# A change to a kernel

A Trainium2 kernel in raw Bass. Each change is traced through the code before it is run; then its result is given, and at the end why.

## The inputs

From the reference program:

~~~python
kernel_name = 'mk_xattn_ffn_d1_seqx_r4_e6dd6f'
~~~

The reference program's inputs, by name, type and shape:

~~~text
x: float32 [32, 128, 512]
ctx_2048: float32 [32, 128, 512]
mask_Bx1xSxS_fk0: float32 [32, 1, 128, 128]
L0_xattn_Wq: float32 [512, 512]
L0_xattn_Wk: float32 [512, 512]
L0_xattn_Wv: float32 [512, 512]
L0_xattn_Wo: float32 [512, 512]
L0_xattn_gate: float32 [1, 32, 1, 1]
L0_ffn_router_w: float32 [8, 512]
L0_ffn_w1: float32 [8, 704, 512]
L0_ffn_w2: float32 [8, 512, 352]
~~~

## The kernel

This version passes the check below. Parts that the changes do not touch are left out, as marked.

~~~python
from contextlib import ExitStack
import numpy as np
import concourse.bass as bass
from concourse import mybir
F32, F32R, F16 = mybir.dt.float32, mybir.dt.float32r, mybir.dt.float16
BF16, I32, U32 = mybir.dt.bfloat16, mybir.dt.int32, mybir.dt.uint32
ALU, ACT, AX = mybir.AluOpType, mybir.ActivationFunctionType, mybir.AxisListType
P = 128
NB = 32
T = NB * P
D = 512
NC_ = D // P
NH = 32
# ... lines 14 to 28 left out
OCTETS = NH // 8
RING = 5
HALVES = ((0, 0), (1, 1), (1, 0), (0, 1))
class Batch:
    def __init__(self, it, off, unroll=2):
        self.it, self.off, self.unroll = it, off, unroll
        self.n = unroll * it + off
        self.par = off % 2
# ... lines 37 to 41 left out
    def __init__(self, sem, per=1):
        self.sem, self.per = sem, per
    def at(self, batch, k=None):
        value = self.per * batch.n + (self.per if k is None else k)
        return max(value, 0) if isinstance(value, int) else value
class ListRows:
    def __init__(self, sem):
        self.sem = sem
    def at(self, batch):
        return 32 * batch.n + 16 * NE
# ... lines 52 to 56 left out
    def at(self, batch):
        value = 16 * batch.use(len(self.sems)) + 16
        return max(value, 0) if isinstance(value, int) else value
def attention_phase(nc, ctx, dram, keep):
# ... lines 61 to 64 left out
    def ev(name, per=1):
        return Event(keep["semaphores"].enter_context(nc.semaphore(name)), per)
# ... lines 67 to 71 left out
    iot, slot, tiles, ends, ex, begin, valid, at, exi, ati = keep["slots"]
    wts = keep["qkv"] + [sb("w_o", [P, NC_, 2, D], F16)]
    wq, wk, wv, wo = wts
    identr = sb("identr", [P, P], F32R)
# ... lines 76 to 81 left out
    xin = sb("xin", [P, 2, D], F32)
    xres = sb("xres", [P, 2, D], F32)
    cin = sb("cin", [P, D], F32)
    msk = sb("msk", [P, 2, P], F32)
    mskp = sb("mskp", [P, 2, 2, P], F32R)
    stat = sb("stat", [P, 2, 8], F32)
    mv = sb("mv", [P, 2, 4], F32)
    mhalf = sb("mhalf", [P, 1], F32)
    xcs = sb("xcs", [P, 2, D], F16)
    xT = sb("xT", [P, 2, NC_, P], F16)
    cT = sb("cT", [P, 2, NC_, P], F16)
    t1 = sb("t1", [P, D], F32)
    t2 = sb("t2", [P, D], F32)
    t3 = sb("t3", [P, D], F32)
    identf = t3[:, 0:P]
    qs = sb("qs", [P, NH, 4, HD], F16)
    ks = sb("ks", [P, NH, 4, HD], F16)
    aks = sb("aks", [P, NH, 4, HD], F16)
    qkk = sb("qkk", [P, RING, 3, 4, P], F16)
    vv = sb("vv", [P, 2, 2, NH, VW], F32)
    mx = sb("mx", [P, 4, PAIRS], F32)
    mr = sb("mr", [P, 4, PAIRS], F32)
    mp = sb("mp", [P, 2, P], BF16)
    mT = sb("mT", [P, 2, P], BF16)
    pr = sb("pr", [P, 2, 4, P], F32)
    avT = sb("avT", [P, 4, P], F32)
    rc = sb("rc", [P, 2, 8], F32)
    part2 = sb("part2", [P, 2, 8, HD], F32)
    on = sb("on", [P, D], F32)
    nat = sb("nat", [P, D], F32)
    oT = sb("oT", [P, 2, NC_, P], F16)
    x2 = sb("x2", [P, D], F32)
    ohs = sb("ohs", [P, 2, D], F16)
    hT = sb("hT", [P, 2, NC_, P], F16)
    rwf = sb("rwf", [P, NC_, NE], F32)
    rw = sb("rw", [P, NC_, 2, NE], F16)
    lg = sb("lg", [P, NE], F32)
    top = sb("top", [P, 8], F32)
    key = sb("key", [P, 2, NE], F32)
    lowest = sb("lowest", [P, 2], F32)
    gap = sb("gap", [P, 4], F32)
    w2nd = sb("w2nd", [P, 1], F32)
    iota8 = sb("iota8", [P, NE], F32)
    ebase = sb("ebase", [P, NE], F32)
    oh = sb("oh", [P, 2, NE], F32)
    sel = sb("sel", [P, NE], BF16)
    unsel = sb("unsel", [P, NE], F32)
    wsel = sb("wsel", [P, NE], F32)
    tok = sb("tok", [P, 2], F32)
    chosen = sb("chosen", [P, 2, NE], F32)
    place = sb("place", [P, 2], F32)
    pos = sb("pos", [P, NE], F32)
    posi = sb("posi", [P, NE], I32)
    row = sb("row", [P, NE, 2], F32)
    st = [ps(f"st{k}", [P, 4, P], F32) for k in range(2)]
    av = [ps(f"av{k}", [P, 4, P], F32) for k in range(2)]
    ma = [ps(f"ma{k}", [P, 512], F32) for k in range(2)]
    md = [ps(f"md{k}", [P, 512], F32) for k in range(2)]
    sm = [bank[:, :].rearrange("p (a n) -> p a n", a=4) for bank in md]
    def half(bank):
        return bank[:, :].bitcast(F16).rearrange("p (a n) -> p a n", a=8)
    x_in, c_in, m_in, w_in = ld("x_in", 2), ld("c_in", 1), ld("m_in", 2), ld("w_in", 1)
    xr_in = ld("xr_in", 2)
    out_st, h2_st = ld("out_st", 1), ld("h2_st", 1)
    list_st, list_held, list_pad = ListRows(ev("list_st").sem), ev("list_held"), ld("list_pad", 1)
    pad_on, pad_c = ev("pad_on"), ev("pad_c")
    const_in, wt_in = ld("const_in", 1), [ld(f"wt_in{k}", 1) for k in range(4)]
    pool_c, dve_c, act_c = ev("pool_c"), ev("dve_c"), ev("act_c")
    iot_d = ev("iot_d")
    wt_hi, wt_lo = ev("wt_hi"), ev("wt_lo")
    x_part = ev("x_part", 2)
    x_ve, x_rs, x_n = (ev(n) for n in ("x_ve", "x_rs", "x_n"))
    x_hi, x_lo, x_tp, x_T = ev("x_hi"), ev("x_lo"), ev("x_tp"), ev("x_T")
    c_hi, c_lo = ev("c_hi"), ev("c_lo")
    ak_p, av_p, q_p, k_p, v_p = (ev(n) for n in ("ak_p", "av_p", "q_p", "k_p", "v_p"))
    ak_hi, ak_lo, av_v, v_v = ev("ak_hi"), ev("ak_lo"), ev("av_v"), ev("v_v")
    q_t1, q_t2, q_r, q_hi, q_lo = (ev(n) for n in ("q_t1", "q_t2", "q_r", "q_hi", "q_lo"))
    k_t1, k_t2, k_r, k_hi, k_lo = (ev(n) for n in ("k_t1", "k_t2", "k_r", "k_hi", "k_lo"))
    m_hi, m_lo = ev("m_hi"), ev("m_lo")
    w_hi, w_lo = ev("w_hi"), ev("w_lo")
# ... lines 162 to 167 stand in the diff
    v_T, v_back = ev("v_T", 4), ev("v_back", 4)
    n_rc, n_rg, n_o2 = (ev(n, 4) for n in ("n_rc", "n_rg", "n_o2"))
    tg_r = sb("tg_r", [P, OCTETS, 2, 4], F32)
    o_hi, o_lo, o_tp, o_T, o_p, x_2 = (ev(n) for n in ("o_hi", "o_lo", "o_tp", "o_T", "o_p", "x_2"))
    h_part = ev("h_part", 2)
    h_ve, h_rs, h_n, h_hi, h_lo = (ev(n) for n in ("h_ve", "h_rs", "h_n", "h_hi", "h_lo"))
    h_tp, h_T, r_p, r_lg = (ev(n) for n in ("h_tp", "h_T", "r_p", "r_lg"))
    r_pick = ev("r_pick", 10)
    r_gap, r_ex, r_weigh = ev("r_gap"), ev("r_ex"), ev("r_weigh", 3)
    r_sel, r_wsel, r_row = (ev(n) for n in ("r_sel", "r_wsel", "r_row"))
    f_p, f_c, f_pos, f_cnt, f_step = ev("f_p"), ev("f_c"), ev("f_pos"), ev("f_cnt"), ev("f_step", 4)
    block = ctx.enter_context(nc.Block())
    A0 = Batch(0, 0)
    def whole(n):
        return isinstance(n.n, int) and n.n == 0
    def walk(eng, step, first, last):
        def near(b, lacks):
            step(b, *(None if d in lacks else b.shift(d) for d in (-2, -1, 1, 2)))
        first(Batch(0, 0))
        for n in range(NB):
            b = Batch(0, n)
            near(b, [d for d in (-2, -1, 1, 2) if not 0 <= n + d < NB])
        last(Batch(0, NB - 1))
    def place_of(n, o):
        k = OCTETS * n.n + o
        return k % RING, Batch(0, (k - RING) // OCTETS), (k - RING) % OCTETS
    def heads(t):
        return t[:, :].rearrange("p (h d) -> p h d", d=HD)
    def twice(t):
        return heads(t).unsqueeze(2).to_broadcast([P, NH, 2, HD])
    def slice_of(n, part):
        return w1s[:, bass.ds(n.n, 1), part, :].rearrange("p a n -> p (a n)")
    def m_bank():
        return md[0][:, :].bitcast(BF16)[:, 0:2 * P].rearrange(
            "p (a n) -> p a n", a=2)
    @block.sync
    def _(sp):
        def load_x(n):
            source = dram["x"](n)
            sp.wait_ge(x_n.sem, x_n.at(n.shift(-2)))
            sp.dma_start(xin[:, n.par, :], source).then_inc(x_in.sem(n), 16)
        def load_residual(n):
            source = dram["x"](n)
            sp.wait_ge(x_2.sem, x_2.at(n.shift(-2)))
            sp.dma_start(xres[:, n.par, :], source).then_inc(xr_in.sem(n), 16)
        def load_c(n):
            source = dram["ctx"](n)
            sp.wait_ge(c_lo.sem, c_lo.at(n.shift(-1)))
            sp.dma_start(cin[:, :], source).then_inc(c_in.sem(n), 16)
        def load_m(n):
            source = dram["mask"](n)
            sp.wait_ge(m_lo.sem, m_lo.at(n.shift(-2)))
            for bank_read in s_max:
                sp.wait_ge(bank_read.sem, bank_read.at(n.shift(-2)))
            sp.dma_start(msk[:, n.par, :], source).then_inc(m_in.sem(n), 16)
        def load_w(n):
            source = dram["w1"](n)
            sp.wait_ge(w_lo.sem, w_lo.at(n.shift(-1)))
            sp.dma_start(wst[:, :], source).then_inc(w_in.sem(n), 16)
        def store(n):
            out, h2 = dram["out"](n), dram["h2"](n)
            sp.wait_ge(x_2.sem, x_2.at(n))
            sp.dma_start(out, x2[:, :]).then_inc(out_st.sem(n), 16)
            sp.wait_ge(h_lo.sem, h_lo.at(n))
            sp.wait_ge(h_hi.sem, h_hi.at(n))
            sp.dma_start(h2, ohs[:, :, :].rearrange("p a n -> p (a n)")).then_inc(h2_st.sem(n), 16)
        for k, n in enumerate((0, 1, 2, 3)):
            stage = keep["stage"](n)
            sp.dma_start(stage, dram["w"][n]).then_inc(wt_in[n].sems[0], 16)
            if k == 0:
                load_c(A0)
                load_x(A0)
                load_m(A0)
                sp.dma_start(rope[:, :, :], dram["rope"]).then_inc(const_in.sems[0], 16)
                sp.dma_start(tg[:, :], dram["gate"].to_broadcast([P, NH])).then_inc(const_in.sems[0], 16)
                sp.dma_start(rwf[:, :, :], dram["router"]).then_inc(const_in.sems[0], 16)
        load_w(A0)
        sp.wait_ge(pad_on.sem, 1)
        sp.dma_start(dram["lists"].rearrange("(k q) n -> k (q n)", k=P), on[:, :]).then_inc(list_pad.sem(A0), 16)
        load_x(A0.shift(1))
# ... lines 248 to 269 left out
    def _(pool):
# ... lines 271 to 341 left out
        def paths_added(n, o):
            gate = tg_r[:, o, :, :].rearrange("p r j -> p (r j)").unsqueeze(2).to_broadcast([P, 8, HD])
# ... lines 344 to 391 left out
    def _(act):
# ... lines 393 to 401 left out
        act.activation(tg_r[:, :, :, :], tg[:, :].rearrange("p (o j r) -> p o r j", o=OCTETS, r=2),
# ... lines 403 to 419 left out
        def adapter_values(n):
            act.wait_ge(av_p.sem, av_p.at(n))
            act.wait_ge(av_pe.sem, av_pe.at(n.shift(-2)))
            act.activation(vv[:, n.par, 1, :, 0:HD], heads(ma[1]), ACT.Copy, scale=1 / WS).then_inc(av_v.sem, 1)
        def mask_hi(n):
            act.wait_ge(m_in.sem(n), m_in.at(n))
            act.wait_ge(t_pe.sem, t_pe.at(n.shift(-2)))
            act.activation(mskp[:, n.par, 0, :], msk[:, n.par, :], ACT.Copy).then_inc(m_hi.sem, 1)
# ... lines 428 to 435 left out
        def own_values(n):
            act.wait_ge(v_p.sem, v_p.at(n))
            act.wait_ge(av_pe.sem, av_pe.at(n.shift(-2)))
            act.activation(vv[:, n.par, 0, :, 0:HD], heads(ma[0]), ACT.Copy, scale=1 / WS).then_inc(v_v.sem, 1)
# ... lines 440 to 446 left out
        def exps(n, u):
# ... lines 448 to 450 left out
            act.activation(pr[:, r, :, :], st[r][:, :, :], ACT.Exp).then_inc(p_ex.sem, 1)
# ... lines 452 to 566 left out
    def _(dve):
# ... lines 568 to 571 left out
        def mask_lo(n):
            dve.wait_ge(m_hi.sem, m_hi.at(n))
            dve.tensor_tensor(mskp[:, n.par, 1, :], msk[:, n.par, :], mskp[:, n.par, 0, :].bitcast(F32),
                              ALU.subtract).then_inc(m_lo.sem, 1)
# ... lines 576 to 578 left out
        def stats_x(n):
            dve.wait_ge(x_in.sem(n), x_in.at(n))
            dve.bn_stats(stat[:, 0, 0:6], xin[:, n.par, :]).then_inc(x_part.sem, 1)
# ... lines 582 to 586 left out
        def norm_x(n):
# ... lines 588 to 590 left out
            dve.tensor_scalar(nat[:, :], xin[:, n.par, :], mv[:, 0, 0:1], mv[:, 0, 3:4], ALU.subtract,
# ... lines 592 to 594 left out
        for bank in av:
            dve.memset(bank[:, :, :], 0.0)
        dve.tensor_copy(ident16[:, :], identf).then_inc(dve_c.sem, 1)
        dve.tensor_copy(identr[:, :], identf).then_inc(dve_c.sem, 1)
# ... lines 599 to 619 left out
        def rotate(n, tab, bank, t, proj, e1, e2, free):
            dve.wait_ge(proj.sem, proj.at(n))
            free()
            cos = rope[:, tab, :].unsqueeze(1).to_broadcast([P, NH, HD])
            dve.tensor_tensor(heads(t), heads(bank), cos, ALU.mult).then_inc(e1.sem, 1)
            for j in range(2):
                a, z = slice(8 * j, 8 * j + 8), slice(8 - 8 * j, 16 - 8 * j)
                sin = rope[:, tab + 1, a].unsqueeze(1).to_broadcast([P, NH, HD // 2])
# ... lines 628 to 641 left out
        def maxima(n, t):
            for k in range(2 * (t % 2), 2 * (t % 2) + 2):
                (path, r), o = HALVES[k], t // 2
                dve.wait_ge(s_pe[r].sem, s_pe[r].at(n, 2 * o + k // 2 + 1))
                if path == 0:
                    dve.tensor_tensor(sm[r][:, :, :], sm[r][:, :, :],
                                      msk[:, n.par, :].unsqueeze(1).to_broadcast([P, 4, P]),
                                      ALU.add).then_inc(s_mask.sem, 1)
                    dve.wait_ge(s_mask.sem, s_mask.at(n, 2 * o + r + 1))
                dve.tensor_reduce(mx[:, 2 * path + r, 4 * o:4 * o + 4], sm[r][:, :, :], AX.X,
                                  ALU.max).then_inc(s_max[r].sem, 1)
        def neg_max(n, b=None):
# ... lines 654 to 656 left out
            rows = mp[:, :, :].rearrange("q a (r k p) -> q (a r) k p", r=2, k=4)
            p3 = [rows[:, :, k, :] for k in range(3)]
# ... lines 659 to 672 left out
        def normal(n, o):
# ... lines 674 to 679 left out
            dve.tensor_tensor(part2[:, :, :, :], bank[:, :, :, 0:HD],
                              rc[:, :, :].unsqueeze(3).to_broadcast([P, 2, 8, HD]), ALU.mult).then_inc(n_o2.sem, 1)
# ... lines 682 to 684 left out
        def residual(n):
# ... lines 686 to 688 left out
            dve.scalar_tensor_tensor(out=x2[:, :], in0=md[1][:, :], scalar=1 / WS, in1=xres[:, n.par, :],
# ... lines 690 to 738 left out
        def router_weights(n):
            dve.wait_ge(r_ex.sem, r_ex.at(n))
            dve.tensor_scalar(gap[:, 2:3], gap[:, 1:2], 1.0, None, ALU.add).then_inc(r_weigh.sem, 1)
            if whole(n):
# ... lines 743 to 747 left out
                dve.tensor_copy(row[:, :, :].bitcast(I32)[:, :, 0], tok[:, 0:1].to_broadcast([P, NE]))
# ... lines 749 to 752 left out
            else:
                dve.wait_ge(list_st.sem, list_st.at(n.shift(-1)))
                dve.tensor_copy(row[:, 0:2, :].bitcast(I32)[:, :, 0],
                                tok[:, 0:1].to_broadcast([P, 2])).then_inc(r_weigh.sem, 1)
# ... lines 757 to 760 left out
        def router_rows(n):
# ... lines 762 to 770 left out
            else:
                dve.tensor_tensor(pos[:, :], pos[:, :], ebase[:, :], ALU.add).then_inc(f_step.sem, 1)
                dve.wait_ge(f_step.sem, f_step.at(n, 1))
                dve.tensor_tensor(chosen[:, :, :], oh[:, :, :], pos[:, :].unsqueeze(1).to_broadcast([P, 2, NE]),
# ... lines 775 to 851 left out
        def experts_slots():
# ... lines 853 to 864 left out
            table(dve.tensor_copy(steps[:, 1:NE, :], steps[:, 0:1, :].to_broadcast([P, NE - 1, T // P])))
            table(dve.tensor_tensor(steps[:, :, :], count[:, :].unsqueeze(2).to_broadcast([P, NE, T // P]),
# ... lines 867 to 869 left out
            table(dve.tensor_tensor(past[:, :, :], ends[:, :].unsqueeze(1).to_broadcast([P, SLOTS, NE]),
                                    slot[:, :].unsqueeze(2).to_broadcast([P, SLOTS, NE]), ALU.is_le))
            table(dve.tensor_tensor(past2[:, :, :], past[:, :, :],
                                    tiles[:, :].unsqueeze(1).to_broadcast([P, SLOTS, NE]), ALU.mult))
            table(dve.tensor_reduce(ex[:, :], past[:, :, :], AX.X, ALU.add))
            table(dve.tensor_reduce(begin[:, :], past2[:, :, :], AX.X, ALU.add))
            table(dve.tensor_scalar(valid[:, :], ex[:, :], float(NE), None, ALU.is_lt))
            table(dve.tensor_tensor(ex[:, :], ex[:, :], valid[:, :], ALU.mult))
            table(dve.tensor_tensor(at[:, :], slot[:, :], begin[:, :], ALU.subtract))
            table(dve.scalar_tensor_tensor(out=at[:, :], in0=ex[:, :], scalar=float(T // P), in1=at[:, :],
                                           op0=ALU.mult, op1=ALU.add))
            table(dve.tensor_copy(exi[:, :], ex[:, :]))
            table(dve.tensor_tensor(ati[:, :], at[:, :], valid[:, :], ALU.mult))
            assert made[0] == TAB
        walk(dve, step, first, last)
    @block.tensor
    def _(pe):
        def transposes(bank, src):
            for part in range(2):
                for c in range(NC_):
                    i = pe.transpose(half(bank)[:, part * NC_ + c, :], src[:, part, c * P:(c + 1) * P], ident16[:, :])
            return i
        def project(bank, xt, w, cols=D):
            for n in range(len(TERMS) * NC_):
                (a, z), c = TERMS[n // NC_], n % NC_
                i = pe.matmul(bank[:, 0:cols], xt[:, a, c, :], w[:, c, z, :], start=(n == 0), stop=(n == 11))
            return i
        def wait_weight(k):
            pe.wait_ge(wt_lo.sem, k)
        def x_turn(n):
            pe.wait_ge(x_hi.sem, x_hi.at(n))
            pe.wait_ge(x_lo.sem, x_lo.at(n))
            pe.wait_ge(v_v.sem, v_v.at(n.shift(-1)))
            transposes(ma[0], xcs).then_inc(x_tp.sem, 1)
        def q(n):
            pe.wait_ge(x_T.sem, x_T.at(n))
            project(ma[0], xT, wq).then_inc(q_p.sem, 1)
        def k(n):
            pe.wait_ge(av_v.sem, av_v.at(n.shift(-1)))
            project(ma[1], xT, wk).then_inc(k_p.sem, 1)
        def ak(n):
            pe.wait_ge(c_hi.sem, c_hi.at(n))
            pe.wait_ge(c_lo.sem, c_lo.at(n))
            pe.wait_ge(k_t1.sem, k_t1.at(n))
            pe.wait_ge(k_t2.sem, k_t2.at(n))
            project(ma[1], cT, wk).then_inc(ak_p.sem, 1)
        def v(n):
            pe.wait_ge(stk_o.sem, stk_o.at(n, GROUPS - 1))
            project(ma[0], xT, wv).then_inc(v_p.sem, 1)
        def avp(n):
            pe.wait_ge(stk_o.sem, stk_o.at(n))
            project(ma[1], cT, wv).then_inc(av_p.sem, 1)
        def turn_pairs(src, bank, at, p0, count):
            for p in range(count):
                pair = src[:, 2 * (p0 + p):2 * (p0 + p) + 2, :, :].rearrange("q h a d -> q (h a d)")
                i = pe.transpose(half(bank)[:, at + p, :], pair, ident16[:, :])
            return i
        def stack(n, g):
            if g == 0:
                pe.wait_ge(q_lo.sem, q_lo.at(n))
                pe.wait_ge(k_lo.sem, k_lo.at(n))
                pe.wait_ge(ak_lo.sem, ak_lo.at(n))
                pe.wait_ge(f_cnt.sem, f_cnt.at(n.shift(-3)))
            if g >= 2:
                pe.wait_ge(stk_o.sem, stk_o.at(n, g - 1))
            turn_pairs(qs, ma[g % 2], 0, 2 * g, 2)
            turn_pairs(ks, ma[g % 2], 2, 2 * g, 2)
            turn_pairs(aks, ma[g % 2], 4, 2 * g, 2).then_inc(stk_t.sem, 1)
        def half_scores(n, o, k):
            path, r = HALVES[k]
            slot, rows = place_of(n, o)[0], slice(64 * r, 64 * r + 64)
            pe.wait_ge(stk_o.sem, stk_o.at(n, 2 * o + 2))
            pe.wait_ge(s_max[r].sem, s_max[r].at(n, 2 * o + k // 2))
            if o == 0 and k < 2:
                pe.wait_ge(r_lg.sem, r_lg.at(n.shift(-2)))
            for j in range(4):
                i = pe.matmul(sm[r][:, j, :], qkk[rows, slot, 0, j, :], qkk[rows, slot, 1 + path, j, :],
                              start=True, stop=True)
            i.then_inc(s_pe[r].sem, 1)
        def scores(n, t):
            for k in range(2):
                half_scores(n, t // 2, 2 * (t % 2) + k)
        def max_turn(n):
            pe.wait_ge(mp3.sem, mp3.at(n))
# ... lines 954 to 974 stand in the diff
                    pe.matmul(st[r][:, j, :], qkk[rows, slot, 1 + path, j, :], qkk[rows, slot, 0, j, :],
                              start=(path == 1 and j == 0), stop=False, skip_group_check=True)
            for j in range(4):
                for r in range(2):
                    rows, p = slice(64 * r, 64 * r + 64), 4 * o + j
                    i = pe.matmul(st[r][:, j, :], hsel[rows, p:p + 1].to_broadcast([64, P]), mT[rows, path, :],
                                  start=False, stop=(j == 3), skip_group_check=True)
                    if j == 3:
                        i.then_inc(t_pe.sem, 1)
        def values(n, u):
            o, path, r = u // 4, u // 2 % 2, u % 2
            pe.wait_ge(p_ex.sem, p_ex.at(n, u + 1))
            if u == 0:
                pe.wait_ge(av_v.sem, av_v.at(n))
                pe.wait_ge(v_v.sem, v_v.at(n))
            if u % 4 == 0:
                pe.wait_ge(n_o2.sem, n_o2.at(n, u // 4 - 1))
            for j in range(4):
                i = pe.matmul(av[o % 2][VC * j:VC * j + VW, 2 * path + r, :], vv[:, n.par, path, 8 * o + 2 * j + r, :],
                              pr[:, r, j, :], start=True, stop=True)
            i.then_inc(av_pe.sem, 1)
        def values_back(n, o):
            pe.wait_ge(v_T.sem, v_T.at(n, o + 1))
            for k in range(4):
                i = pe.transpose(av[o % 2][:, k, :], avT[:, k, :], identr[:, :].bitcast(F32))
            i.then_inc(v_back.sem, 1)
        def out_turn(n):
            pe.wait_ge(o_hi.sem, o_hi.at(n))
            pe.wait_ge(o_lo.sem, o_lo.at(n))
            transposes(md[0], ohs).then_inc(o_tp.sem, 1)
        def out_project(n):
            pe.wait_ge(o_T.sem, o_T.at(n))
            project(md[1], oT, wo).then_inc(o_p.sem, 1)
        def h_turn(n):
            pe.wait_ge(h_lo.sem, h_lo.at(n))
            pe.wait_ge(h_hi.sem, h_hi.at(n))
            transposes(md[0], ohs).then_inc(h_tp.sem, 1)
        def router(n):
            pe.wait_ge(h_T.sem, h_T.at(n))
            project(md[1], hT, rw, NE).then_inc(r_p.sem, 1)
        def places(n, query_batch=None):
            pe.wait_ge(r_sel.sem, r_sel.at(n))
            pe.wait_ge(f_cnt.sem, f_cnt.at(n.shift(-1)))
            if query_batch:
                pe.wait_ge(q_t1.sem, q_t1.at(query_batch))
                pe.wait_ge(q_t2.sem, q_t2.at(query_batch))
            pe.matmul(ma[0][:, 0:NE], tri[:, :], sel[:, :], start=True, stop=True)
            pe.matmul(ma[0][:, NE:2 * NE], ones[:, :], sel[:, :], start=True, stop=True).then_inc(f_p.sem, 1)
# ... lines 1023 to 1028 stand in the diff
            if n:
                ak(n)
            values(b, 0)
            values(b, 1)
            scores_T(b, 1)
            if d:
                out_project(d)
            if c:
# ... lines 1037 to 1042 stand in the diff
            values(b, 4)
            if n:
                stack(n, 1)
            values(b, 5)
            scores_T(b, 3)
            values_back(b, 0)
            if n:
                stack(n, 2)
            values(b, 6)
            if d:
                h_turn(d)
            if n:
                stack(n, 3)
# ... lines 1056 to 1061 stand in the diff
            values(b, 8)
            if n:
                scores(n, 1)
                stack(n, 4)
            values(b, 9)
            scores_T(b, 5)
            if n:
                scores(n, 2)
                stack(n, 5)
            values(b, 10)
            values_back(b, 1)
# ... lines 1073 to 1078 stand in the diff
                scores(n, 4)
            values(b, 12)
            if n:
                stack(n, 7)
                scores(n, 5)
            values(b, 13)
            scores_T(b, 7)
            values_back(b, 2)
            if n:
                v(n)
                scores(n, 6)
            values(b, 14)
            if m:
                x_turn(m)
            values(b, 15)
            if n:
                avp(n)
                scores(n, 7)
            values_back(b, 3)
            if m:
                q(m)
            if n:
                max_turn(n)
        def first(n):
            pe.wait_ge(dve_c.sem, 1)
            x_turn(n)
            wait_weight(1)
            q(n)
            wait_weight(2)
            k(n)
            ak(n)
            for g in range(4):
                stack(n, g)
            for t in range(GROUPS):
                if t in (2, 3, 4, 5):
                    stack(n, t + 2)
                scores(n, t)
            wait_weight(4)
            pe.wait_ge(dve_c.sem, 4)
            v(n)
            x_turn(n.shift(1))
            avp(n)
            q(n.shift(1))
            max_turn(n)
        def last(n):
            out_turn(n)
            out_project(n)
            places(n.shift(-1))
            h_turn(n)
            router(n)
            places(n)
        walk(pe, step, first, last)
def expert_phase(nc, ctx, dram, keep):
    def sb(name, shape, dt):
        return ctx.enter_context(nc.sbuf_tensor(name, shape, dt))
    def ps(name, shape, dt):
        return ctx.enter_context(nc.psum_tensor(name, shape, dt))
    def sem(name):
        return keep["semaphores"].enter_context(nc.semaphore(name))
    def ev(name, per=1):
        return Event(sem(name), per)
    w1s, count, ident16, held = keep["w1s"], keep["count"], keep["ident16"], keep["held"]
    tab = keep["tab"]
    iot, slot, tiles, ends, ex, begin, valid, at, exi, ati = keep["slots"]
    KF = len(FCH)
    w2f = keep["w2f"] + [sb("w2f3", [P, KF, D], F32)]
    w2s = sb("w2s", [P, NE, KF, 2, D], F16)
    lrow = sb("lrow", [P, LB, 2], F32)
    wrow = sb("wrow", [P, 2], F32)
    hg = sb("hg", [P, 2, 2, D], F16)
    hgT = sb("hgT", [P, 2, 2, NC_, P], F16)
    sg = sb("sg", [P, F], F32)
    ya = sb("ya", [P, F], F32)
    yp = sb("yp", [P, 2, F], F16)
    yT = sb("yT", [P, 2, KF, P], F16)
    yo = [sb(f"yo{k}", [P, D], F32) for k in range(LB)]
    dst = sb("dst", [P, LB], I32)
    y1 = [[ps(f"y1_{k}{j}", [P, 512], F32) for j in range(2)] for k in range(2)]
    px = ps("px", [P, 8, P], F16)
    py = ps("py", [P, 8, P], F16)
    y2 = [ps(f"y2_{k}", [P, 512], F32) for k in range(2)]
    w2_in = keep["w2_in"]
    w2_hi, w2_lo = ev("w2_hi"), ev("w2_lo")
# ... lines 1162 to 1164 left out
    gather_held = ev("gather_held")
    add_held = ev("add_held")
    w_row, g_tp, g_T, gate_p, up_p, g_silu, y_a, y_hi, y_lo, y_tp, y_T, y_p, y_o = (
        ev(n) for n in ("w_row", "g_tp", "g_T", "gate_p", "up_p", "g_silu", "y_a", "y_hi", "y_lo", "y_tp",
# ... lines 1169 to 1202 left out
    def _(pool):
        def gather(s):
# ... lines 1205 to 1208 left out
            pool.indirect_dma_start(
                out=hg[:, s.par, :, :].rearrange("p a n -> p (a n)"), out_offset=None, in_=dram["h2_rows"],
# ... lines 1211 to 1233 left out
    def _(act):
        def rows_turned(s):
            act.wait_ge(g_tp.sem, g_tp.at(s))
            act.wait_ge(up_p.sem, up_p.at(s.shift(-2)))
            act.activation(hgT[:, s.par, :, :, :].rearrange("p a c n -> p (a c) n"), px[:, :, :],
# ... lines 1239 to 1245 left out
        def step(s, is_first, is_last):
            act.wait_ge(gate_p.sem, gate_p.at(s))
            act.wait_ge(y_a.sem, y_a.at(s.shift(-1)))
            act.activation(sg[:, :], y1[s.par][0][:, 0:F], ACT.Silu, scale=1 / WS).then_inc(g_silu.sem, 1)
# ... lines 1250 to 1258 left out
        def expert_out(s):
# ... lines 1260 to 1262 left out
            act.activation(yo[s.off % LB][:, :], y2[s.par][:, :], ACT.Copy, scale=wrow[:, s.par:s.par + 1]
# ... lines 1264 to 1266 left out
    def _(dve):
# ... lines 1268 to 1273 left out
        def step(s, is_first, is_last):
# ... lines 1275 to 1278 left out
            dve.scalar_tensor_tensor(out=wrow[:, s.par:s.par + 1], in0=lrow[:, s.off % LB, 1:2],
# ... lines 1280 to 1285 left out
            dve.scalar_tensor_tensor(out=ya[:, :], in0=y1[s.par][1][:, 0:F], scalar=YS / WS, in1=sg[:, :],
# ... lines 1287 to 1291 left out
            for part in range(2):
                dve.tensor_copy(yT[:, part, 0:2, :], py[:, KF * part:KF * part + 2, :])
                i = dve.tensor_copy(yT[0:96, part, 2, :], py[0:96, KF * part + 2, :])
# ... lines 1295 to 1297 left out
    def _(pe):
        def turn_rows(s):
            pe.wait_ge(g_in.sem(s), g_in.at(s))
            pe.wait_ge(g_T.sem, g_T.at(s.shift(-1)))
            for part in range(2):
                for c in range(NC_):
                    i = pe.transpose(px[:, part * NC_ + c, :], hg[:, s.par, part, c * P:(c + 1) * P], ident16[:, :])
            i.then_inc(g_tp.sem, 1)
        def inner(s, j, e):
# ... lines 1307 to 1309 left out
            for a, z in TERMS:
                for c in range(NC_):
                    w = w1s[:, bass.ds(e * NC_ + c, 1), z, j * F:(j + 1) * F].rearrange("p a n -> p (a n)")
                    i = pe.matmul(y1[s.par][j][:, 0:F], hgT[:, s.par, a, c, :], w, start=(n == 0), stop=(n == 11))
                    n += 1
            i.then_inc((gate_p, up_p)[j].sem, 1)
        def turn_inner(s):
            pe.wait_ge(y_hi.sem, y_hi.at(s))
            pe.wait_ge(y_lo.sem, y_lo.at(s))
            for part in range(2):
                for k, (f0, fn) in enumerate(FCH):
                    i = pe.transpose(py[0:fn, KF * part + k, :], yp[:, part, f0:f0 + fn], ident16[:, :])
            i.then_inc(y_tp.sem, 1)
        def outer(s, e):
# ... lines 1324 to 1326 left out
            for a, z in TERMS:
                for k, (f0, fn) in enumerate(FCH):
                    w = w2s[0:fn, bass.ds(e, 1), k, z, :].rearrange("p a n -> p (a n)")
                    i = pe.matmul(y2[s.par][:, :], yT[0:fn, a, k, :], w, start=(n == 0), stop=(n == 8))
# ... lines 1331 to 1422 left out
~~~

## The check

Each version is built for the chip and then run in the instruction-level simulator with its race detector on. The run must end, and the outputs must be finite and agree with the reference within bounds. A version can fail by a data race, a semaphore race, a deadlock, NaN or inf, wrong values, a read of memory that it has not written, or a refusal by the build. The simulator fills memory that was never written with NaN and refuses most reads of bytes that still belong to an earlier tile.

## Change 1, to the kernel above

~~~diff
--- before.py
+++ after.py
@@ -162,6 +162,7 @@
     stk_t, stk_o = ev("stk_t", GROUPS), ev("stk_o", GROUPS)
     s_mask = ev("s_mask", GROUPS)
     s_pe = [ev("s_pe_even", GROUPS), ev("s_pe_odd", GROUPS)]
+    m_far = ev("m_far", 2 * OCTETS)
     s_max = [ev("s_max_even", GROUPS), ev("s_max_odd", GROUPS)]
     m_part, mp3, mp_t, m_T = ev("m_part", 4), ev("mp3"), ev("mp_t"), ev("m_T")
     t_pe, p_ex, av_pe, n_o = ev("t_pe", 2 * GROUPS), ev("p_ex", 2 * GROUPS), ev("av_pe", 2 * GROUPS), ev("n_o", 4)
@@ -954,21 +955,32 @@
             for path in range(2):
                 i = pe.transpose(m_bank()[:, path, :], mp[:, path, :], ident_bf[:, :])
             i.then_inc(mp_t.sem, 1)
+        def mask_half(n, far):
+            for part in range(2):
+                for r in range(2):
+                    rows = slice(64 * (r ^ far), 64 * (r ^ far) + 64)
+                    i = pe.matmul(st[r][:, :, rows], mskp[rows, n.par, part, :],
+                                  identr[rows, rows].unsqueeze(1).to_broadcast([64, 4, 64]), start=(far == 1 and part == 0),
+                                  stop=False, skip_group_check=True)
+                    if far and part:
+                        i.then_inc(m_far.sem, 1)
+        def mask_far(n, o):
+            if o == 0:
+                pe.wait_ge(m_lo.sem, m_lo.at(n))
+                pe.wait_ge(m_hi.sem, m_hi.at(n))
+            else:
+                pe.wait_ge(p_ex.sem, p_ex.at(n, 4 * o))
+            mask_half(n, 1)
         def scores_T(n, w):
             o, path = w // 2, w % 2
             slot = place_of(n, o)[0]
             if w == 0:
                 pe.wait_ge(m_T.sem, m_T.at(n))
-                pe.wait_ge(m_lo.sem, m_lo.at(n))
-                pe.wait_ge(m_hi.sem, m_hi.at(n))
+            if path == 0:
+                pe.wait_ge(m_far.sem, m_far.at(n, 2 * o + 2))
+                mask_half(n, 0)
             else:
                 pe.wait_ge(p_ex.sem, p_ex.at(n, 2 * w))
-            if path == 0:
-                for r in range(2):
-                    for part in range(2):
-                        pe.matmul(st[r][:, :, :], mskp[:, n.par, part, :],
-                                  identr[:, :].unsqueeze(1).to_broadcast([P, 4, P]), start=(part == 0), stop=False,
-                                  skip_group_check=True)
             for j in range(4):
                 for r in range(2):
                     rows = slice(64 * r, 64 * r + 64)
@@ -1023,6 +1035,7 @@
         def step(b, c, d, n, m):
             if n:
                 k(n)
+            mask_far(b, 0)
             scores_T(b, 0)
             if d:
                 out_turn(d)
@@ -1037,6 +1050,7 @@
                 places(c, n)
             values(b, 2)
             values(b, 3)
+            mask_far(b, 1)
             scores_T(b, 2)
             if n:
                 stack(n, 0)
@@ -1056,6 +1070,7 @@
             values(b, 7)
             if d:
                 router(d)
+            mask_far(b, 2)
             scores_T(b, 4)
             if n:
                 scores(n, 0)
@@ -1073,6 +1088,7 @@
             if n:
                 scores(n, 3)
             values(b, 11)
+            mask_far(b, 3)
             scores_T(b, 6)
             if n:
                 stack(n, 6)
~~~

### Trace

1. The diff, hunk by hunk.
- Hunk 1 adds one semaphore, `m_far = ev("m_far", 2 * OCTETS)`. `OCTETS` = 32 // 8 = 4, so `per` = 8.
- Hunk 2 adds `mask_half` and `mask_far` on the tensor queue. They read `mskp` and `identr` and write banks `st[0]` and `st[1]`. In `scores_T`, the `m_lo`/`m_hi` waits at w = 0 are removed, the `p_ex` wait is kept only for path 1, and the four full-height mask matmuls go, replaced by an `m_far` wait and `mask_half(n, 0)`.
- Hunks 3 to 6 put `mask_far(b, o)` directly before `scores_T(b, 2 * o)` for o = 0, 1, 2, 3.

2. Arithmetic of the mask. The old product was out[m, j, c] = sum over k of `mskp[k, m]` times identity[k, c], which is `mskp[c, m]` for 128 columns. With far = 1 and r = 0, `rows` = 64:128. The stationary operand is `mskp[64:128, n.par, part, :]`, shape [64, 128]. The moving operand is `identr[64:128, 64:128]` broadcast to [64, 4, 64], and the output is `st[0][:, :, 64:128]`. For column c in 64..127 only k = c is nonzero, and that k lies in the rows. The result is again `mskp[c, m]`. With r = 1, `rows` = 0:64 and the output is `st[1][:, :, 0:64]`. The near call gives r = 0 columns 0:64 and r = 1 columns 64:128. Each bank thus gets both column halves, with parts 0 and 1 summed. No term is missing and none is doubled.

3. Written bits. The `start` flag is `far == 1 and part == 0`. Are the near columns overwritten, or added to the last octet's scores? `st[r]` is [P, 4, P] float32, 2048 bytes per partition, so exactly one bank. The Trainium skill's PSUM page states that a first matmul clears the bits of the whole 2 KiB bank on every quadrant it writes, data untouched. M = 128, so all four quadrants are covered. Order for `st[0]`:
- far part 0 clears the bank, then overwrites and sets columns 64:128;
- far part 1 adds to those columns;
- near part 0 finds the bits of 0:64 clear, overwrites and sets them;
- near part 1 adds.

The path 0 scores then run with `start=(path == 1 and j == 0)` = False and add onto all 128 columns of each j. At path 1, j = 0 clears the bank; later j overwrite, as before. At the next octet, far part 0 clears again. The sums are right for o = 0, 1, 2 and 3.

4. Row tiles. The PSUM page warns that TensorE writes from different row tiles into one bank and quadrant may collide, so queue order alone is not enough. The accesses to `st[0]` by row tile are: far uses partitions 64:128; near, scores and the `hsel` product use 0:64. `st[1]` is the mirror.
- Far to near: near follows `pe.wait_ge(m_far.sem, m_far.at(n, 2 * o + 2))`. The increments are attached to the part 1 matmuls of r = 0 and r = 1, two per call. For n = 0, o = 0 the wait is 2; for n = 0, o = 3 it is 8; for n = 1, o = 0 it is 8 + 2 = 10; for n = 31, o = 3 it is 248 + 8 = 256. The totals issued by then are 2, 8, 10 and 256, so both last matmuls must complete. Part 0 is earlier in the queue, and the TensorE page has matmuls complete in program order.
- Inside far: `st[0]` only sees tile 64:128, and `st[1]` only tile 0:64. Concurrent ones go to different banks.
- Near to scores: same row tile for each bank.
- Earlier scores to far: this is the remaining pair, taken next.

5. Far against what came before in `st`. For o = 1, `mask_far` waits `p_ex.at(n, 4)`. That equals the old `p_ex.at(n, 2 * w)` with w = 2. For o = 2 and 3 the counts are 8 and 12, again 2w. `exps` increments `p_ex` from the activation that reads `st[r]`. Its waits are in left-out lines, but its data comes from the matmuls that increment `t_pe`, and those lines are unchanged. So the ACT read is complete before far writes, and the old row-tile matmuls lie behind it.

6. For o = 0 there is no `p_ex` wait. Could the far matmuls overwrite the last exps of batch b - 1? The queue has already passed `values(b - 1, 15)`, which waits `p_ex.at(n, 16)` for that batch, and `values(b - 1, 14)`, which waits 15. Those cover both banks. In between are `avp`, `scores(n, 7)`, `values_back`, `q`, `max_turn`, and `k`, which write `ma`, `md` and `av`. For batch 0, none of the printed first-phase tensor code writes `st`. The removed w = 0 branch had no `p_ex` wait either, and `values` supplies it.

7. Operands ready. The removed `m_lo`/`m_hi` waits stand in `mask_far` at o = 0, which precedes every use in the batch, near included. `m_T` is still waited before the scores that read `mT`. Far does not read `mT`. `identr` is written by the second `dve_c` increment, and `first` waits `dve_c` at 4 before any `step`.

8. Overwrite of `mskp`. `mask_hi` waits `t_pe.at(n.shift(-2))`, all 16 increments. The last mask matmul of a batch is near at o = 3, issued before the `t_pe` matmuls of w = 6 and 7. In-order matmul completion keeps those reads ahead of the count. `mask_lo` follows through `m_hi`. Two parities of `mskp` stay enough.

9. Deadlock. Every `mask_far` is immediately ahead of the matching `scores_T`, so nothing another engine needs is moved behind a new wait. At o = 0 the mask waits merely precede `m_T`. At o = 1, 2, 3, `values(b, 3)`, `values(b, 7)` and `values(b, 11)` have already waited 4, 8 and 12. The `m_far` wait needs only matmuls issued just before on the same queue. No cycle forms.

10. Semaphore. Only the tensor queue increments and waits on `m_far`, it is cumulative, and nothing printed clears it. A rough count of the phase's events is a little over 100, with a few dozen more in the expert phase, which is below the 256 on the core, of which some are reserved.

11. Legality. Both operands start at the same partition, 0 or 64, legal row tile positions with K = 64. The output starts at partition 0 with M = 128. N = 4 × 64 = 256 columns within one bank. The destination is 3-D with steps 128 and 1, and the moving operand has a zero step in the middle. Both operands are float32r, as before. What is new is float32r on a 64-row tile. The Trainium skill states no ban, but no printed matmul shows that combination, so some doubt remains.

12. Weighing. Values, bits, row-tile order and buffer reuse all hold. The riskiest new access is the near write into `st[r]` after a far write from the other row tile. It is closed by `pe.wait_ge(m_far.sem, m_far.at(n, 2 * o + 2))`. The residual doubt is a builder rule on the float32r half-height matmul. The forecast is that the check is passed.

Verdict before the run: it passes the check (chance of passing: 87 in 100).

### Result

The version passed the check.

## Why change 1 passed

A near version failed with a data race:

~~~text
PsumBankConflict: PSUM bank conflict (core 0): PE WRITE(st0) and the earlier PE WRITE(st0) both use PSUM bank 0, partitions 0-31, and nothing orders them: the earlier instruction is PE instruction #217 and engine PE is only synchronized with PE instructions through #202. PSUM collision: two Tensor Engine matmuls from different row tiles (stationary operands at SBUF partitions 0 and 64, tiling mode 64x128) write the same PSUM bank quadrant (partitions 0-127 and 0-127) without ordering. The PE array runs different row tiles of one tiling mode concurrently; on trn2 this is NRT error 1004 (PSUM_COLLISION) at 4 or more fp32 columns per matmul and silently wrong sums at 1-2 columns.
[cut]
~~~

From that version to this one:

~~~diff
--- before.py
+++ after.py
@@ -163,4 +163,5 @@
     s_mask = ev("s_mask", GROUPS)
     s_pe = [ev("s_pe_even", GROUPS), ev("s_pe_odd", GROUPS)]
+    m_far = ev("m_far", 2 * OCTETS)
     s_max = [ev("s_max_even", GROUPS), ev("s_max_odd", GROUPS)]
     m_part, mp3, mp_t, m_T = ev("m_part", 4), ev("mp3"), ev("mp_t"), ev("m_T")
@@ -955,4 +956,20 @@
                 i = pe.transpose(m_bank()[:, path, :], mp[:, path, :], ident_bf[:, :])
             i.then_inc(mp_t.sem, 1)
+        def mask_half(n, far):
+            for part in range(2):
+                for r in range(2):
+                    rows = slice(64 * (r ^ far), 64 * (r ^ far) + 64)
+                    i = pe.matmul(st[r][:, :, rows], mskp[rows, n.par, part, :],
+                                  identr[rows, rows].unsqueeze(1).to_broadcast([64, 4, 64]), start=(far == 1 and part == 0),
+                                  stop=False, skip_group_check=True)
+                    if far and part:
+                        i.then_inc(m_far.sem, 1)
+        def mask_far(n, o):
+            if o == 0:
+                pe.wait_ge(m_lo.sem, m_lo.at(n))
+                pe.wait_ge(m_hi.sem, m_hi.at(n))
+            else:
+                pe.wait_ge(p_ex.sem, p_ex.at(n, 4 * o))
+            mask_half(n, 1)
         def scores_T(n, w):
             o, path = w // 2, w % 2
@@ -960,16 +977,9 @@
             if w == 0:
                 pe.wait_ge(m_T.sem, m_T.at(n))
-                pe.wait_ge(m_lo.sem, m_lo.at(n))
-                pe.wait_ge(m_hi.sem, m_hi.at(n))
+            if path == 0:
+                pe.wait_ge(m_far.sem, m_far.at(n, 2 * o + 2))
+                mask_half(n, 0)
             else:
                 pe.wait_ge(p_ex.sem, p_ex.at(n, 2 * w))
-            if path == 0:
-                for swap in range(2):
-                    for part in range(2):
-                        for r in range(2):
-                            rows = slice(64 * (r ^ swap), 64 * (r ^ swap) + 64)
-                            pe.matmul(st[r][:, :, rows], mskp[rows, n.par, part, :],
-                                      identr[rows, rows].unsqueeze(1).to_broadcast([64, 4, 64]), start=(part == 0),
-                                      stop=False, skip_group_check=True)
             for j in range(4):
                 for r in range(2):
@@ -1026,4 +1036,5 @@
             if n:
                 k(n)
+            mask_far(b, 0)
             scores_T(b, 0)
             if d:
@@ -1040,4 +1051,5 @@
             values(b, 2)
             values(b, 3)
+            mask_far(b, 1)
             scores_T(b, 2)
             if n:
@@ -1059,4 +1071,5 @@
             if d:
                 router(d)
+            mask_far(b, 2)
             scores_T(b, 4)
             if n:
@@ -1076,4 +1089,5 @@
                 scores(n, 3)
             values(b, 11)
+            mask_far(b, 3)
             scores_T(b, 6)
             if n:
~~~

The new risk is two row tiles writing one `st` bank. For `st[0]`, `mask_far` uses partitions 64:128 as stationary, while `mask_half(n, 0)`, the scores and the `hsel` product use 0:64. The PSUM page leaves it to software to order writes from different row tiles.

`pe.wait_ge(m_far.sem, m_far.at(n, 2 * o + 2))` orders far before near, since each call increments twice, on the part 1 matmuls. In the other direction, `p_ex.at(n, 4 * o)` keeps far behind the exps that read the bank. At o = 0 the previous batch's `values(b, 14)` and `values(b, 15)` do this.

The near version ran `for swap in range(2)` with no wait between the swaps. Its message names two PE writes to `st0`, stationary operands at partitions 0 and 64, with PE synchronized only through #202 while the earlier write is #217. The pair is likely the swap 0 and swap 1 mask matmuls.

A second difference is `start=(part == 0)` in both swaps. By the PSUM page the second clears the bank's bits, so path 0 scores would overwrite the first swap's mask columns (not run). `start=(far == 1 and part == 0)` clears once per octet.

On a chip. No chip run of this version is shown, and a pass in the simulator leaves that open.

The trace in hindsight. Step 4 decided it: it separated the row tiles per bank and recounted the `m_far` waits (2, 8, 10, 256). Steps 5 and 6 closed the opposite direction, and step 3 closed the written bits, which the near version had also wrong. Step 5 rested partly on left-out lines of `exps`, and said so. Step 10's semaphore count was rough. The doubt in step 11 about float32r matmuls on 64 rows is settled for the builder and simulator: this version passed with them, and the near version built and ran them until the conflict.

To carry over. When a matmul into one PSUM bank is split over row tiles of one tiling mode, list the stationary start partitions of each write to the same bank quadrant and require a completion wait or an explicit drain at every change of tile, in both directions. Then check that `start` clears the bank only once before the columns that must accumulate.
